# A change to a kernel

A Trainium2 kernel in raw Bass. Each change is traced through the code before it is run; then its result is given, and at the end why.

## The inputs

From the reference program:

~~~python
kernel_name = 'mk_lm_tower_d1_tok_ids1024_r4_8096b7'
~~~

The reference program's inputs, by name, type and shape:

~~~text
x: int32 [32, 128]
L0_tok_emb_W: float32 [256, 64]
L0_tok_emb_b: float32 [256]
L0_tok_Wq: float32 [256, 256]
L0_tok_bq: float32 [256]
L0_tok_Wk: float32 [256, 256]
L0_tok_bk: float32 [256]
L0_tok_Wv: float32 [256, 256]
L0_tok_bv: float32 [256]
L0_tok_Wo: float32 [256, 256]
L0_tok_bo: float32 [256]
L0_attn_Wq: float32 [256, 256]
L0_attn_Wk: float32 [256, 256]
L0_attn_Wv: float32 [256, 256]
L0_attn_Wbeta: float32 [256, 16]
L0_attn_Wg: float32 [256, 256]
L0_attn_Wout: float32 [256, 256]
L0_attn_ln_g: float32 [256]
L0_attn_ln_b: float32 [256]
L0_ffn_gate_w: float32 [32, 256]
L0_ffn_gate_b: float32 [32]
L0_ffn_w1: float32 [32, 257, 1024]
L0_ffn_w2: float32 [32, 1025, 256]
~~~

## The kernel

This version passes the check below. Parts that the changes do not touch are left out, as marked.

~~~python
import concourse.bass as bass
from concourse import mybir
from contextlib import ExitStack
F32 = mybir.dt.float32
I32 = mybir.dt.int32
ALU = mybir.AluOpType
ACT = mybir.ActivationFunctionType
AX = mybir.AxisListType
P = 128
B, T = 32, 128
E, C = 256, 64
H, D = 16, 16
X, HID, TOPK = 32, 1024, 8
KT = E // P
PAIRS = B // 2
HP = H // 2
GB = P // H
QB = P // X
QUADS = B // QB
NPROJ = 4 * E + H
HT = HID // P
EPS = 1e-5
BIG = 1e30
START = 16
class Chain:
    def __init__(self, eng, sem):
        self.eng, self.sem, self.base, self.k, self.i, self.per, self.first = eng, sem, 0, 0, None, 0, 0
# ... lines 28 to 31 left out
    def link(self, ins):
        self.k += 1
        ins.then_inc(self.sem, 1)
        self.eng.wait_ge(self.sem, self.value())
    def enter(self, i, per, first=0):
        self.base, self.k, self.i, self.per, self.first = self.base + self.k, 0, i, per, first
# ... lines 38 to 40 left out
def tower(nc, a, out):
    with ExitStack() as life:
        sems = {}
        fresh = []
        def sem(name):
            assert name not in sems, name
            sems[name] = life.enter_context(nc.semaphore(name))
            if "chain" not in name:
                fresh.append(sems[name])
            return sems[name]
        def sb(ctx, name, shape, dt=F32, side=None):
            return ctx.enter_context(nc.sbuf_tensor(name, shape, dt, **({"side": side} if side else {})))
        def pb(ctx, name, width):
            return ctx.enter_context(nc.psum_tensor(name, [P, width], F32))
# ... lines 55 to 59 left out
        m["rec_out"] = nc.dram_tensor("rec_out", [B, E, T], F32, kind="Internal").ap()
# ... lines 61 to 63 left out
        for name, shape in (("w_out", [P, KT, E]), ("ln_gb", [P, 2, KT]), ("gb", [P, 1])):
            m[name] = sb(life, name, shape)
        tables = life.enter_context(ExitStack())
        m["h_tab"] = sb(tables, "h_tab", [P, PAIRS, E], side="right")
        m["g_tab"] = sb(tables, "g_tab", [P, PAIRS, E], side="right")
        m["onehot"] = sb(tables, "onehot", [P, PAIRS, T], side="right")
        m["ao"] = [sb(tables, f"ao{i}", [P, QB, KT, T], side="right") for i in range(2)]
# ... lines 71 to 80 stand in the diff
            recurrence(nc, a, m, sem, lambda n, s, d=F32: sb(mid, n, s, d), lambda n, w: pb(mid, n, w))
        held.close()
        for name, shape in (("h2", [P, B, E]), ("picked", [P, QUADS, T]), ("merged", [P, KT, X, B]),
                            ("b1_sb", [X, HID]), ("b2_sb", [X, E])):
            m[name] = sb(life, name, shape)
        weights = life.enter_context(ExitStack())
        m["w1_sb"] = [sb(weights, "w1_sb0", [P, QB, KT, HID])]
# ... lines 88 to 106 left out
def inverse_root(nc, ch, x, y, t):
    ch.link(nc.vector.tensor_scalar(t.bitcast(I32), x.bitcast(I32), 1, None, ALU.logical_shift_right))
    ch.link(nc.vector.tensor_scalar(y.bitcast(I32), t.bitcast(I32), -1.0, float(0x5F3759DF), ALU.mult, ALU.add))
    for _ in range(3):
        ch.link(nc.vector.scalar_tensor_tensor(t, y, -0.5, y, ALU.mult, ALU.mult))
        ch.link(nc.vector.tensor_tensor(t, t, x, ALU.mult))
        ch.link(nc.vector.scalar_tensor_tensor(y, t, 1.5, y, ALU.add, ALU.mult))
def bcast_rows(vec, parts=P):
    return vec.partition_broadcast(parts)
def token_attention(nc, a, m, sem, sb):
# ... lines 117 to 119 left out
    w_nat = sb("w_nat", [P, 4, KT, E])
    w_t = sb("w_t", [P, 4, KT, E])
    bqk = sb("bqk", [P, 2, KT])
    bv_b, bo_b = sb("bv_b", [P, E]), sb("bo_b", [P, E])
    tok = sb("tok", [P, PAIRS, T], I32)
    cid = sb("cid", [P, 1])
    col_head = sb("col_head", [P, GB])
    row_half = sb("row_half", [P, 2])
    ident64 = sb("ident64", [P, C])
    cnt, stats6, same_half = m["cnt"], m["stats6"], m["same_half"]
    cnt1, absent = sb("cnt1", [P, PAIRS]), sb("absent", [P, PAIRS])
    log_diag = sb("log_diag", [P, PAIRS, C])
    logc = sb("logc", [P, PAIRS, C])
    emb_t = sb("emb_t", [P, KT, P])
    q_t = sb("q_t", [P, KT, P])
    k_t = sb("k_t", [P, KT, C])
    k_heads = sb("k_heads", [P, KT, GB, C])
    v_tab = sb("v_tab", [P, E])
    v_pair = sb("v_pair", [P, HP, 2, D])
    base = sb("base", [P, E])
    score = sb("score", [P, H, C])
# ... lines 141 to 179 stand in the diff
            pch.link(nc.gpsimd.memset(ident[:], 0.0))
            pch.link(nc.gpsimd.affine_select(out=ident[:], in_=ident[:], compare_op=ALU.not_equal, fill=1.0,
                                             base=0, pattern=[[-1, P]], channel_multiplier=1))
            for s in range(2):
                pch.link(nc.gpsimd.iota(cid[s * C:(s + 1) * C], pattern=[[0, 1]], base=0, channel_multiplier=1,
                                        allow_small_or_imprecise_dtypes=True))
            pch.link(nc.gpsimd.memset(m["mhalf"][:], -0.5))
            for s in range(2):
                pch.link(nc.gpsimd.memset(row_half[s * C:(s + 1) * C, s:s + 1], 1.0))
                pch.link(nc.gpsimd.memset(row_half[s * C:(s + 1) * C, 1 - s:2 - s], 0.0))
            pch.link(nc.gpsimd.memset(col_head[:], 1.0))
            pch.link(nc.gpsimd.affine_select(out=col_head[:], in_=col_head[:], compare_op=ALU.is_ge, fill=0.0,
# ... lines 192 to 208 stand in the diff
                                                   None, ALU.add)
            last.then_inc(emb_ok, 1)
            dve.wait_ge(masks, START + 1)
            dve.wait_ge(ld_x, START + 32)
# ... lines 213 to 219 stand in the diff
                                               float(D) ** -0.5, ALU.add, ALU.mult)
            last.then_inc(q_ok, 1)
            for k in range(KT):
# ... lines 223 to 235 stand in the diff
            nc.vector.tensor_tensor(v_pair[:], v_tab[:].rearrange("p (g s d) -> p g s d", s=2, d=D),
                                    half.unsqueeze(3).broadcast_to([P, HP, 2, D]), ALU.mult)
# ... lines 238 to 253 stand in the diff
                                     start=ki == 0, stop=ki == KT - 1)
            for ko in range(KT):
                for ki in range(KT):
                    last = nc.tensor.matmul(ps[4][:, 2 * P + ko * C:2 * P + (ko + 1) * C],
# ... lines 258 to 278 stand in the diff
        logit = [sbx(f"logit{i}", [P, H, C]) for i in range(2)]
        prob = [sbx(f"prob{i}", [P, H * C]) for i in range(2)]
        prob_t = [sbx(f"prob_t{i}", [P, HP, P]) for i in range(2)]
        half = [sbx(f"half{i}", [P, H, C // 2]) for i in range(2)]
        quarter = [sbx(f"quarter{i}", [P, H, C // 4]) for i in range(2)]
        den = [sbx(f"den_h{i}", [P, H]) for i in range(2)]
        rden = [sbx(f"rden_h{i}", [P, H]) for i in range(2)]
# ... lines 286 to 295 left out
        def par(name):
            return [sem(f"{name}{i}") for i in range(2)]
        sc_ok, lg_ok, ex_ok, hf_ok, dn_ok, rd_ok, rr_ok, rs_mm, rs_ok = (
# ... lines 299 to 301 left out
        TURNS = PAIRS // 2
# ... lines 303 to 305 left out
        def turns(work, enter=None):
# ... lines 307 to 311 left out
        def run(eng, work, enter=None, leave=None):
            prefix = turns(work)
            next(prefix)
            with eng.Fori(2, TURNS) as t:
                if enter:
                    enter(t)
                for s in range(2):
                    work(*pairs(t, s, range(4)))
            if leave:
# ... lines 321 to 329 stand in the diff
                pool.wait_ge(ex_ok[s], START + i)
                nc.gpsimd.tensor_tensor(logit[s][:], score[:],
                                        logc[:, bass.ds(2 * i + s, 1)].broadcast_to([P, H, C]), ALU.add)\
                    .then_inc(sc_ok[s], 1)
            def partial_sums(i, s):
                p = prob[s][:].rearrange("p (h c) -> p h c", c=C)
                pool.wait_ge(ex_ok[s], START + i + 1)
                pool.wait_ge(rd_ok[s], START + i)
                nc.gpsimd.tensor_tensor(half[s][:], p[:, :, 0:C // 2], p[:, :, C // 2:], ALU.add).then_inc(hf_ok[s], 1)
# ... lines 339 to 348 left out
        def _(dve):
            ch = Chain(dve, sem("v_chain1"))
            def softmax_input(i, s):
# ... lines 352 to 354 left out
                nc.vector.tensor_tensor(logit[s][:], logit[s][:], top.unsqueeze(2).broadcast_to([P, H, C]),
                                        ALU.subtract).then_inc(lg_ok[s], 1)
            def denominators(i, s):
# ... lines 358 to 360 left out
                nc.vector.reciprocal(rden[s][:], den[s][:]).then_inc(rd_ok[s], 1)
            def normalise(i, s):
# ... lines 363 to 365 left out
                nc.vector.tensor_tensor(cx_t[s][:].rearrange("p k c -> p (k c)"), ps_c[s][:, 0:E],
                                        r_sp[s][:].rearrange("p k c -> p (k c)"), ALU.mult).then_inc(cx_ok[s], 1)
            def output(i, s):
                dve.wait_ge(y_mm[s], START + i + 1)
                dve.wait_ge(h_ok[s], START + i)
                nc.vector.tensor_tensor(yrow[s][:], ps_y[s][:, 0:E], base[:], ALU.add).then_inc(y_ok[s], 1)
# ... lines 372 to 385 left out
        def _(act):
            def exponential(i, s):
# ... lines 388 to 390 left out
                nc.scalar.activation(prob[s][:], logit[s][:].rearrange("p h c -> p (h c)"),
                                     ACT.Exp).then_inc(ex_ok[s], 1)
            def copy_prob(i, s):
                act.wait_ge(pt_mm[s], START + i + 1)
                act.wait_ge(cx_mm[s], START + i)
                nc.scalar.copy(prob_t[s][:].rearrange("p g c -> p (g c)"), ps_t[:]).then_inc(pt_ok[s], 1)
            def repeat_inverse(i, s):
                act.wait_ge(rd_ok[s], START + i + 1)
                act.wait_ge(rs_mm[s], START + i)
                nc.scalar.copy(r_rep[s][:], rden[s][:].unsqueeze(2).broadcast_to([P, H, D])).then_inc(rr_ok[s], 1)
            def copy_spread(i, s):
                act.wait_ge(rs_mm[s], START + i + 1)
                act.wait_ge(cx_ok[s], START + i)
                nc.scalar.copy(r_sp[s][:].rearrange("p k c -> p (k c)"), ps_c[s][:, E:2 * E]).then_inc(rs_ok[s], 1)
            def keep_row(i, s):
# ... lines 406 to 415 stand in the diff
                    repeat_inverse(*p1)
                if p3:
                    keep_row(*p3)
            run(nc.scalar, work)
        @block.tensor
        def _(pe):
# ... lines 422 to 435 left out
            def spread(i, s):
                pe.wait_ge(rr_ok[s], START + i + 1)
                pe.wait_ge(rs_ok[s], START + i)
                for k in range(KT):
                    last = nc.tensor.transpose(ps_c[s][:, E + k * P:E + (k + 1) * P],
                                               r_rep[s][:, k * GB:(k + 1) * GB].rearrange("p h d -> p (h d)"), ident[:])
                last.then_inc(rs_mm[s], 1)
# ... lines 443 to 447 left out
                                            start=k == 0, stop=k == KT - 1)
                last.then_inc(y_mm[s], 1)
            def work(p0, p1, p2, p3):
                if p1:
# ... lines 452 to 461 stand in the diff
TV = 2 * PAIRS
HB = E // KT // D
IB = 4
UT = 2 * IB * T
# ... lines 466 to 472 stand in the diff
    ex2 = sb("ex2", [P, PAIRS])
    mean_row, var_row = sb("mean_row", [P, PAIRS]), sb("var_row", [P, PAIRS])
    mean_b = sb("mean_b", [P, PAIRS])
# ... lines 476 to 490 stand in the diff
        ps_qk = [ctx.enter_context(nc.psum_tensor(f"ps_qk{i}", [P, 2 * E], F32)) for i in range(2)]
        ps_vg = [ctx.enter_context(nc.psum_tensor(f"ps_vg{i}", [P, 2 * E], F32)) for i in range(2)]
# ... lines 493 to 508 stand in the diff
            mean_r, var_r = mean_row[:], var_row[:]
            nc.vector.tensor_scalar(wn[:], cnt[:], 1.0 / T, None, ALU.mult)
            ch.link(row_statistics(nc, ch, stats6[:], mean_r, var_r, dm[:], 0.0))
            nc.vector.tensor_tensor(wm[:, 0], wn[:], mean_r, ALU.mult).then_inc(w_ok, 1)
            dve.wait_ge(sum_mm, START + 1)
            ch.link(nc.vector.tensor_tensor(dm[:], mean_r, ps[0][:, 0:PAIRS], ALU.subtract))
            ch.link(nc.vector.tensor_tensor(ex2[:], dm[:], dm[:], ALU.mult))
            ch.link(nc.vector.tensor_tensor(ex2[:], ex2[:], var_r, ALU.add))
            nc.vector.tensor_tensor(wm[:, 1], wn[:], ex2[:], ALU.mult).then_inc(w_ok, 1)
            nc.vector.tensor_copy(mean_b[:], ps[0][:, 0:PAIRS])
            dve.wait_ge(sum_mm, START + 2)
# ... lines 520 to 523 left out
            nc.vector.scalar_tensor_tensor(shift_b[:], mean_b[:], -1.0, rstd[:, 0], ALU.mult, ALU.mult)\
                .then_inc(sh_ok, 1)
            def rows(i, s):
                r = 2 * i + s
                dve.wait_ge(xt_mm[s], START + i)
                nc.vector.tensor_scalar(x1[s][:].unsqueeze(1), h_tab[:, bass.ds(r, 1)], mean_row[:, bass.ds(r, 1)],
                                        rstd[:, 1, bass.ds(r, 1)], ALU.subtract, ALU.mult).then_inc(x_ok[s], 1)
            def values(i, s):
                r = 2 * i + s
# ... lines 533 to 569 stand in the diff
                step(i, ahead=False)
        @block.scalar
        def _(act):
            def copy_rows(i, s):
                act.wait_ge(xt_mm[s], START + i + 1)
                act.wait_ge(vg_mm[s], START + i)
                nc.scalar.copy(x1_t[s][:].rearrange("p k c -> p (k c)"), ps_x[s][:, 0:E]).then_inc(xt_ok[s], 1)
            def activations(i, s):
# ... lines 578 to 589 stand in the diff
                h = h_tab[:, bass.ds(r, 1)].rearrange("p o e -> p (o e)")
                nc.scalar.activation(h, h, ACT.Identity, bias=shift_b[:, bass.ds(r, 1)], scale=rstd[:, 0, bass.ds(r, 1)])
            def step(i, ahead=True):
                for s in range(2):
# ... lines 594 to 598 left out
            act.wait_ge(sh_ok, START + 1)
# ... lines 600 to 605 left out
        def _(pe):
            for n in range(2):
                pe.wait_ge(w_ok, START + n + 1)
                nc.tensor.matmul(ps[n][:, 0:PAIRS], same_half[:], wm[:, n], start=True, stop=True).then_inc(sum_mm, 1)
            pe.wait_ge(ld_a, START + 16 * 5)
            def transpose_rows(i, s):
                pe.wait_ge(x_ok[s], START + i + 1)
                pe.wait_ge(xt_ok[s], START + i)
                for k in range(KT):
                    last = nc.tensor.transpose(ps_x[s][:, k * P:(k + 1) * P], x1[s][:, k * P:(k + 1) * P], ident[:])
                last.then_inc(xt_mm[s], 1)
            def project(i, s):
                pe.wait_ge(xt_ok[s], START + i + 1)
                pe.wait_ge(raw_ok[s], START + i)
# ... lines 620 to 622 left out
                last.then_inc(qk_mm[s], 1)
                pe.wait_ge(bt_ok[s], START + i)
                pe.wait_ge(vg_free[s], START + i)
# ... lines 626 to 629 left out
                last.then_inc(vg_mm[s], 1)
# ... lines 631 to 633 left out
                    if ahead:
                        transpose_rows(i + 1, s)
            for s in range(2):
                transpose_rows(0, s)
# ... lines 638 to 643 stand in the diff
            i, n = i + 1, n - 2 * UN
        while n < 0:
            i, n = i - 1, n + 2 * UN
        self.i, self.n = i, n
        self.u = 2 * UN * i + n
        self.pair, self.s = 2 * i + n // UN, n // UN
        self.v = 4 * i + n // 4
        self.k, self.block = n // 4 % 2, n % 4
        self.first = n % UN == 0
def recurrence(nc, a, m, sem, sb, pb):
    ident, onehot, tab, sel, rec_out = m["ident"], m["onehot"], m["tab"], m["sel"], m["rec_out"]
# ... lines 655 to 667 left out
    TURNS = PAIRS // 2
    with ExitStack() as ctx:
        block = ctx.enter_context(nc.Block())
        (k_ok, st_ok, q_mm, q_ok, x_mm, u_mm, a_ok, t_dve, t_pool, t_act, sc_ok, rd_ok, sm_ok, oe_ok) = (
            sem(n) for n in ("rk_ok", "rst_ok", "rq_mm", "rq_ok", "rx_mm", "ru_mm", "ra_ok", "rt_dve", "rt_pool",
                             "rt_act", "rsc_ok", "rrd_ok", "rsm_ok", "roe_ok"))
# ... lines 674 to 700 left out
        def _(pool):
            def readout(i, n):
# ... lines 703 to 705 left out
                if x.first:
                    pool.wait_ge(q_ok, START + x.pair + 1)
                nc.gpsimd.tensor_tensor(read[n % 2][:], state[n % 4][:].rearrange("p (b i t) -> p b i t", b=2, i=IB),
                                        q_pos[x.s][:, :, x.k].unsqueeze(2).broadcast_to([P, 2, IB, T]), ALU.mult)\
                    .then_inc(rd_ok, 1)
            def late_updates(i, n):
# ... lines 712 to 715 left out
                nc.gpsimd.tensor_tensor(out, feat, k_feat.rearrange("p (h j) -> p h j", j=D).unsqueeze(1)
                                        .broadcast_to([P, D // 2, HB, D]), ALU.mult).then_inc(t_pool, 1)
# ... lines 718 to 727 left out
        def _(act):
            def statics(i, n):
# ... lines 730 to 732 left out
                act.wait_ge(q_mm, START + x.pair - 1)
                nc.scalar.copy(hot[x.s][:].unsqueeze(1), onehot[:, bass.ds(x.pair, 1)])
                nc.scalar.copy(q_st[x.s][:].unsqueeze(1), tab[:, bass.ds(x.pair, 1), 0]).then_inc(st_ok, 1)
            def queries(i, n):
                x = Unit(i, n)
                act.wait_ge(q_mm, START + x.pair + 1)
                act.wait_ge(rd_ok, START + x.u - UN)
                nc.scalar.copy(q_pos[x.s][:], ps_x[:].rearrange("p (b w) -> p b w", b=2)[:, :, 0:KT * T]
                               .rearrange("p b (k t) -> p b k t", k=KT)).then_inc(q_ok, 1)
            def factors(i, n):
                x = Unit(i, n)
                act.wait_ge(x_mm, START + x.u + 1)
                act.wait_ge(sc_ok, START + x.u - 1)
                nc.scalar.activation(fac[n % 2][:].rearrange("p (n t) -> p n t", t=T)[:, :, 1:],
                                     ps_x[:].rearrange("p (n t) -> p n t", t=T)[:, :, 1:],
                                     ACT.Copy, bias=1.0, scale=-1.0).then_inc(a_ok, 1)
            def outputs(i, n):
                x = Unit(i, n)
                act.wait_ge(sm_ok, START + 4 * x.v + 4)
                if not (isinstance(x.v, int) and x.v < 2):
                    act.wait_ge(o_st[x.k], START + 64 * x.pair)
                nc.scalar.copy(osb[x.k][:], ps_o[:, x.k * 256:(x.k + 1) * 256].rearrange("p (b t) -> p b t", b=2))\
                    .then_inc(oe_ok, 1)
            def mirror(i, n):
# ... lines 757 to 759 left out
                nc.scalar.copy(rows[:, D // 2:, :, 0:D // 2],
                               rows[:, 0:D // 2, :, D // 2:].rearrange("p j h i -> p i h j")).then_inc(t_act, 1)
            def turn(i, first=False, last=False):
                for n in range(2 * UN):
                    if n % UN == 1 and not (last and n > UN):
                        statics(i, n - 1 + UN)
                    if not (last and n == 2 * UN - 1):
                        if n % UN == UN - 1:
                            queries(i, n + 1)
                        factors(i, n + 1)
                    if n % 4 == 1 and not (first and n == 1):
                        outputs(i, n - 5)
# ... lines 772 to 779 stand in the diff
                turn(i)
            turn(TURNS - 1, last=True)
            outputs(TURNS - 1, 2 * UN - 4)
        @block.vector
        def _(dve):
            ch = Chain(dve, sem("v_chain4"))
            def tables(i, n, piece):
                x = Unit(i, n)
                which, half = ((0, 0), (1, 0), (0, 1))[piece]
                dve.wait_ge(k_ok, START + x.pair + 1)
# ... lines 790 to 796 left out
            def scan(i, n):
                x = Unit(i, n)
                dve.wait_ge(a_ok, START + x.u + 1)
                dve.wait_ge(u_mm, START + x.u + 1)
                dve.wait_ge(rd_ok, START + x.u - 3)
                nc.vector.tensor_tensor_scan(state[n % 4][:], fac[n % 2][:], ps_u[n % 2][:], 0.0, ALU.mult, ALU.add)\
                    .then_inc(sc_ok, 1)
            def turn(i, last=False):
                for n in range(2 * UN):
                    scan(i, n)
                    if n % 4 < 3 and not (last and n >= 2 * UN - 4):
# ... lines 808 to 815 stand in the diff
        @block.tensor
        def _(pe):
            def keys(i, n):
                x = Unit(i, n)
                pe.wait_ge(t_dve, START + 3 * x.v)
                nc.tensor.matmul(ps_k[:], ident[:],
                                 tab[:, bass.ds(x.pair, 1), 1].rearrange("p o c -> p (o c)"),
                                 start=True, stop=True).then_inc(k_ok, 1)
            def expand(dst, col, stationary, pos):
                last = None
                for b in range(2):
                    rows = slice(b * C, (b + 1) * C)
# ... lines 828 to 837 stand in the diff
            def updates(i, n):
                x = Unit(i, n)
                if x.block == 0:
                    pe.wait_ge(t_dve, START + 3 * x.v + 2)
                if x.block == 2:
                    pe.wait_ge(t_pool, START + x.v + 1)
                pe.wait_ge(sc_ok, START + x.u - 1)
# ... lines 845 to 859 stand in the diff
                last.then_inc(x_mm, 1)
            def sums(i, n):
                x = Unit(i, n)
                pe.wait_ge(rd_ok, START + x.u + 1)
# ... lines 864 to 870 left out
            def turn(i, first=False, last=False):
                for n in range(2 * UN):
                    if not (last and n == 2 * UN - 1):
                        if n % UN == UN - 1:
                            queries(i, n + 1)
# ... lines 876 to 891 stand in the diff
            turn(TURNS - 1, last=True)
            for n in range(2 * UN - 2, 2 * UN):
                sums(TURNS - 1, n)
def table_views(m, dst, x, which, half):
    rows = slice(half * D // 2, (half + 1) * D // 2)
    feat = m["tab"][:, bass.ds(x.pair, 1), 2 + which, x.k * P:(x.k + 1) * P].rearrange("p o (h i) -> p i (o h)", i=D)
    return (dst[x.k][:, rows].rearrange("p i (h j) -> p i h j", j=D),
            feat[:, rows].unsqueeze(3).broadcast_to([P, D // 2, HB, D]))
def load_output_constants(eng, a, m, done):
# ... lines 901 to 905 left out
    for j in range(QB):
        eng.dma_start(m["gb"][j * X:(j + 1) * X], a["L0_ffn_gate_b"].unsqueeze(1)).then_inc(done, 16)
# ... lines 908 to 910 left out
def recurrent_outputs(nc, a, m, sem, sb, replace_tables):
# ... lines 912 to 934 left out
    with ExitStack() as ctx:
# ... lines 936 to 949 left out
        pch, ch = Chain(nc.gpsimd, sem("p_chain1")), Chain(nc.vector, sem("v_chain5"))
# ... lines 951 to 953 left out
        def sync_program(sp, tail):
# ... lines 955 to 962 left out
            for k in range(KT):
                sp.wait_ge(o_st[k], START + 64 * PAIRS)
# ... lines 965 to 977 left out
        def gpsimd_program(pool, tail):
            def first_root(q):
# ... lines 980 to 982 left out
                nc.gpsimd.tensor_tensor(shift[:], neg[:], rs[:, 0], ALU.mult).then_inc(o_pow, 1)
# ... lines 984 to 992 left out
        def scalar_program(act, tail):
            def copy_picks(q):
                act.wait_ge(o_pt, START + q + 1)
                nc.scalar.copy(pm_t[:], ps_m[:, 0:P]).then_inc(o_ptok, 1)
            def copy_sums(q):
                act.wait_ge(o_mm, START + q + 1)
                nc.scalar.copy(msb[:], ps_m[:, 0:E]).then_inc(o_mmc, 1)
# ... lines 1000 to 1048 left out
            if not tail:
                nc.scalar.preload_act_table(ACT.Exp)
                act.wait_ge(o_gwt, START + 1)
                nc.scalar.copy(gw_t[:], ps_l[:, 0:KT * X].rearrange("p (k x) -> p k x", k=KT)).then_inc(o_gwt_ok, 1)
                act.wait_ge(o_w, START + 16 * 8)
            each_step(tail, work)
        def vector_program(dve, tail):
# ... lines 1056 to 1062 left out
            def input_statistics(q):
# ... lines 1064 to 1067 left out
                nc.vector.tensor_scalar(ve[:, 0], mv[:, 0, :, 1], EPS, None, ALU.add).then_inc(o_bn, 1)
            def h2_statistics(q):
                dve.wait_ge(o_hc, START + q + 1)
                statistics(h2[:, QB * q:QB * (q + 1)], 1)
                nc.vector.tensor_scalar(ve[:, 1], mv[:, 1, :, 1], EPS, None, ALU.add).then_inc(o_bn2, 1)
# ... lines 1073 to 1079 left out
            def gate(q):
# ... lines 1081 to 1083 left out
                nc.vector.tensor_tensor(y, y, ps_h[:], ALU.mult).then_inc(o_y, 1)
            def softmax_input(q):
                dve.wait_ge(o_lg, START + q + 1)
                ch.link(nc.vector.tensor_scalar(lg[:], ps_l[:, 0:T], gb[:, 0:1], None, ALU.add))
                nc.vector.tensor_reduce(nmx[:], lg[:], AX.X, ALU.max, negate=True).then_inc(o_nm, 1)
            def pick(q):
# ... lines 1090 to 1096 left out
                nc.vector.scalar_tensor_tensor(picked[:, q], rep[:], 0.0, pr[:], ALU.is_lt, ALU.mult).then_inc(o_pm, 1)
# ... lines 1098 to 1233 left out
def load_w1(eng, a, x, h, dst, done):
    eng.dma_start(dst[:, :, h],
                  a["L0_ffn_w1"][bass.ds(x, QB), 0:E].rearrange("x (p k) n -> k p x n", k=KT)[h]).then_inc(done[h], 16)
# ... lines 1237 to 1241 left out
def experts(nc, a, m, sem, sb):
# ... lines 1243 to 1245 left out
    sel = [sb(f"sel{s}", [X, QB, B]) for s in range(2)]
# ... lines 1247 to 1249 left out
    with ExitStack() as ctx:
# ... lines 1251 to 1257 left out
        TURNS = X // QB // 2
        @block.scalar
        def _(act):
            def operands(i, s):
# ... lines 1262 to 1264 left out
                nc.scalar.copy(sel[s][:], ident[0:X, bass.ds(QB * q, QB)].unsqueeze(2)
                               .broadcast_to([X, QB, B])).then_inc(mq_ok, 1)
# ... lines 1267 to 1279 left out
        def _(sp):
            m["start"](sp)
            def store(q):
                sp.wait_ge(eo_ok, START + q + 1)
                sp.dma_start(exp_out[:, bass.ds(QB * q, QB)].rearrange("b x e -> x b e"),
                             eo[:, bass.ds(q, 1)].rearrange("p i e -> p (i e)")).then_inc(eo_st, 16)
# ... lines 1286 to 1307 left out
        def _(dve):
            with nc.vector.Fori(0, TURNS) as i:
                for s in range(2):
# ... lines 1311 to 1316 left out
                    nc.vector.tensor_copy(eo[:, bass.ds(2 * i + s, 1)], ps_2[s][:, 0:E].unsqueeze(1)).then_inc(eo_ok, 1)
# ... lines 1318 to 1369 left out
def combine(nc, m, sem, out):
    h2, picked, exp_out = m["h2"], m["picked"], m["exp_out"]
    with ExitStack() as ctx:
        def sbx(n, s):
            return ctx.enter_context(nc.sbuf_tensor(n, s, F32))
# ... lines 1375 to 1380 left out
        def par(name):
            return [sem(f"{name}{i}") for i in range(2)]
        f_mm, f_add, f_out = (par(n) for n in ("z_mm", "z_add", "z_out"))
        f_ld = sem("z_ld")
        TURNS = QUADS // 2
# ... lines 1386 to 1444 left out
~~~

## The check

Each version is built for the chip and then run in the instruction-level simulator with its race detector on. The run must end, and the outputs must be finite and agree with the reference within bounds. A version can fail by a data race, a semaphore race, a deadlock, NaN or inf, wrong values, a read of memory that it has not written, or a refusal by the build. The simulator fills memory that was never written with NaN and refuses most reads of bytes that still belong to an earlier tile.

## Change 1, to the kernel above

~~~diff
--- before.py
+++ after.py
@@ -71,10 +71,14 @@
         m["sel"] = sb(tables, "sel", [P, 4, 32], side="right")
         for name, shape in (("cnt", [P, PAIRS]), ("stats6", [P, PAIRS, 6]), ("same_half", [P, P]), ("gw", [X, E])):
             m[name] = sb(tables, name, shape, side="right")
+        held = life.enter_context(ExitStack())
+        m["w_all"] = sb(held, "w_all", [P, KT, NPROJ])
         with ExitStack() as front:
             token_attention(nc, a, m, sem, lambda n, s, d=F32: sb(front, n, s, d))
-        held = life.enter_context(ExitStack())
         m["tab"] = sb(held, "tab", [P, PAIRS, 4, E])
+        for name, shape in (("newton", [P, 4 * H]), ("norm2", [P, 2, 2 * H]), ("rnorm", [P, 2, 2 * H]),
+                            ("sq", [P, 2, 2 * H, D]), ("beta", [P, PAIRS, H])):
+            m[name] = sb(held, name, shape)
         with ExitStack() as front:
             recurrent_inputs(nc, a, m, sem, lambda n, s, d=F32: sb(front, n, s, d))
         with ExitStack() as mid:
@@ -141,39 +145,51 @@
     with ExitStack() as ctx:
         ps = [ctx.enter_context(nc.psum_tensor(f"s_ps{i}", [P, 512], F32)) for i in range(8)]
         block = ctx.enter_context(nc.Block())
-        ld_w, ld_e, ld_x = sem("ld_w"), sem("ld_e"), sem("ld_x")
-        iota_done, masks, mset = sem("iota_done"), sem("masks"), sem("mset")
-        w_tp, w_cp = sem("w_tp"), sem("w_cp")
+        ld_w = [sem(f"ld_w{n}") for n in range(4)]
+        ld_e, ld_bq, ld_bv, ld_x = (sem(n) for n in ("ld_e", "ld_bq", "ld_bv", "ld_x"))
+        masks, w_tp, w_cp = sem("masks"), sem("w_tp"), sem("w_cp")
         emb_ok, q_mm, q_ok, k_ok = (sem(n) for n in ("emb_ok", "q_mm", "q_ok", "k_ok"))
         s_mm, e_tp, c_dg, c_mm, c1_ok, ln_ok = (sem(n) for n in ("s_mm", "e_tp", "c_dg", "c_mm", "c1_ok", "ln_ok"))
         vch = sem("v_chain0")
         @block.sync
         def _(sp):
-            m["start"](sp)
+            def weights(n):
+                w = ("L0_tok_Wq", "L0_tok_Wk", "L0_tok_Wv", "L0_tok_Wo")[n]
+                sp.dma_start(w_nat[:, n], a[w].rearrange("(k p) i -> p k i", p=P)).then_inc(ld_w[n], 16)
+            for n in range(2):
+                weights(n)
             for s in range(2):
                 src = a["x"].rearrange("(r s) t -> s r t", s=2)[s]
                 sp.dma_start(tok[s * C:(s + 1) * C], src.partition_broadcast(C)).then_inc(ld_x, 16)
-            for n, w in enumerate(("L0_tok_Wq", "L0_tok_Wk", "L0_tok_Wv", "L0_tok_Wo")):
-                sp.dma_start(w_nat[:, n], a[w].rearrange("(k p) i -> p k i", p=P)).then_inc(ld_w, 16)
+            for n in range(2, 4):
+                weights(n)
+            m["start"](sp)
         @block.scalar
         def _(act):
             act.dma_start(emb_w[:], a["L0_tok_emb_W"].rearrange("(k p) c -> p k c", p=P)).then_inc(ld_e, 16)
             act.dma_start(emb_bc[:], a["L0_tok_emb_b"].rearrange("(k p) -> p k", p=P), allow_slow_non_contiguous=True).then_inc(ld_e, 16)
-            act.dma_start(bqk[:, 0], a["L0_tok_bq"].rearrange("(k p) -> p k", p=P), allow_slow_non_contiguous=True).then_inc(ld_e, 16)
-            act.dma_start(bqk[:, 1], a["L0_tok_bk"].rearrange("(k p) -> p k", p=P), allow_slow_non_contiguous=True).then_inc(ld_e, 16)
-            act.dma_start(bv_b[:], bcast_rows(a["L0_tok_bv"])).then_inc(ld_e, 16)
-            act.dma_start(bo_b[:], bcast_rows(a["L0_tok_bo"])).then_inc(ld_e, 16)
-            for n in range(4):
+            act.dma_start(bqk[:, 0], a["L0_tok_bq"].rearrange("(k p) -> p k", p=P), allow_slow_non_contiguous=True).then_inc(ld_bq, 16)
+            act.dma_start(bqk[:, 1], a["L0_tok_bk"].rearrange("(k p) -> p k", p=P), allow_slow_non_contiguous=True).then_inc(ld_bq, 16)
+            act.dma_start(bv_b[:], bcast_rows(a["L0_tok_bv"])).then_inc(ld_bv, 16)
+            act.dma_start(bo_b[:], bcast_rows(a["L0_tok_bo"])).then_inc(ld_bv, 16)
+            nc.scalar.preload_act_table(ACT.Ln)
+            def copy_weights(n):
                 act.wait_ge(w_tp, START + n + 1)
                 nc.scalar.copy(w_t[:, n], ps[n][:].rearrange("p (k o) -> p k o", k=KT)).then_inc(w_cp, 1)
+            for n in range(2):
+                copy_weights(n)
             act.wait_ge(c1_ok, START + 1)
             nc.scalar.activation(cnt1[:], cnt1[:], ACT.Ln).then_inc(ln_ok, 1)
-            for k in range(KT):
-                act.wait_ge(s_mm, START + k + 1)
-                nc.scalar.copy(score[:, k * GB:(k + 1) * GB], ps[2 + k][:].rearrange("p (h c) -> p h c", c=C))
+            for n in range(2, 4):
+                copy_weights(n)
+            act.wait_ge(ln_ok, START + 1)
+            nc.scalar.preload_act_table(ACT.Exp)
             for k in range(2):
                 act.wait_ge(c_mm, START + k + 1)
                 nc.scalar.copy(logc[:, k * PAIRS // 2:(k + 1) * PAIRS // 2], ps[6 + k][:].rearrange("p (r c) -> p r c", c=C))
+            for k in range(KT):
+                act.wait_ge(s_mm, START + k + 1)
+                nc.scalar.copy(score[:, k * GB:(k + 1) * GB], ps[k][:].rearrange("p (h c) -> p h c", c=C))
         @block.gpsimd
         def _(pool):
             pch = Chain(pool, sem("p_chain0"))
@@ -192,17 +208,17 @@
                                              base=0, pattern=[[-D, GB]], channel_multiplier=1))
             pch.link(nc.gpsimd.affine_select(out=col_head[:], in_=col_head[:], compare_op=ALU.is_ge, fill=0.0,
                                              base=D - 1, pattern=[[D, GB]], channel_multiplier=-1))
-            pch.link(nc.gpsimd.memset(m["sel"][:], 0.0))
-            for q in range(4):
-                pch.link(nc.gpsimd.tensor_copy(m["sel"][:, q].rearrange("p (h q) -> p h q", q=4)[:, :, q], col_head[:]))
             pch.link(nc.gpsimd.memset(same_half[:], 0.0))
             for s in range(2):
                 pch.link(nc.gpsimd.memset(same_half[s * C:(s + 1) * C, s * C:(s + 1) * C], 1.0))
             nc.gpsimd.tensor_tensor(ident64[:], ident[:, 0:C], ident[:, C:P], ALU.add).then_inc(masks, 1)
+            pch.link(nc.gpsimd.memset(m["sel"][:], 0.0))
+            for q in range(4):
+                pch.link(nc.gpsimd.tensor_copy(m["sel"][:, q].rearrange("p (h q) -> p h q", q=4)[:, :, q], col_head[:]))
         @block.vector
         def _(dve):
             ch = Chain(dve, vch)
-            dve.wait_ge(ld_e, START + 96)
+            dve.wait_ge(ld_e, START + 32)
             for k in range(KT):
                 for s in range(2):
                     last = nc.vector.tensor_scalar(emb_t[:, k, s * C:(s + 1) * C], emb_w[:, k], emb_bc[:, k:k + 1],
@@ -213,7 +229,12 @@
             ch.link(nc.vector.tensor_scalar(onehot[:], tok[:], cid[:, 0:1], None, ALU.is_equal))
             ch.link(nc.vector.reduce_sum(cnt[:], onehot[:], AX.X))
             nc.vector.tensor_scalar(cnt1[:], cnt[:], 1.0, None, ALU.max).then_inc(c1_ok, 1)
-            nc.vector.tensor_scalar(absent[:], cnt[:], 1.0, 0.0, ALU.subtract, ALU.min)
+            ch.link(nc.vector.tensor_scalar(absent[:], cnt[:], 1.0, 0.0, ALU.subtract, ALU.min))
+            dve.wait_ge(ln_ok, START + 1)
+            ch.link(nc.vector.scalar_tensor_tensor(cnt1[:], absent[:], BIG, cnt1[:], ALU.mult, ALU.add))
+            nc.vector.tensor_tensor(log_diag[:], ident64[:].unsqueeze(1).broadcast_to([P, PAIRS, C]),
+                                    cnt1[:].unsqueeze(2).broadcast_to([P, PAIRS, C]), ALU.mult).then_inc(c_dg, 1)
+            dve.wait_ge(ld_bq, START + 32)
             dve.wait_ge(q_mm, START + 1)
             for k in range(KT):
                 last = nc.vector.tensor_scalar(q_t[:, k], ps[4][:, k * P:(k + 1) * P], bqk[:, 0, k:k + 1],
@@ -223,13 +244,9 @@
                 ch.link(nc.vector.tensor_scalar(k_t[:, k], ps[4][:, 2 * P + k * C:2 * P + (k + 1) * C],
                                                 bqk[:, 1, k:k + 1], None, ALU.add))
             for k in range(KT):
-                last = nc.vector.tensor_tensor(k_heads[:, k], k_t[:, k].unsqueeze(1).broadcast_to([P, GB, C]),
-                                               col_head[:].unsqueeze(2).broadcast_to([P, GB, C]), ALU.mult)
-            last.then_inc(k_ok, 1)
-            dve.wait_ge(ln_ok, START + 1)
-            ch.link(nc.vector.scalar_tensor_tensor(cnt1[:], absent[:], BIG, cnt1[:], ALU.mult, ALU.add))
-            nc.vector.tensor_tensor(log_diag[:], ident64[:].unsqueeze(1).broadcast_to([P, PAIRS, C]),
-                                    cnt1[:].unsqueeze(2).broadcast_to([P, PAIRS, C]), ALU.mult).then_inc(c_dg, 1)
+                nc.vector.tensor_tensor(k_heads[:, k], k_t[:, k].unsqueeze(1).broadcast_to([P, GB, C]),
+                                        col_head[:].unsqueeze(2).broadcast_to([P, GB, C]), ALU.mult).then_inc(k_ok, 1)
+            dve.wait_ge(ld_bv, START + 32)
             dve.wait_ge(e_tp, START + 1)
             ch.link(nc.vector.tensor_tensor(v_tab[:], ps[5][:, 0:E], bv_b[:], ALU.add))
             half = row_half[:].unsqueeze(1)
@@ -238,16 +255,18 @@
             ch.link(nc.vector.tensor_tensor(base[:], ps[5][:, E:2 * E], bo_b[:], ALU.add))
         @block.tensor
         def _(pe):
-            pe.wait_ge(masks, START + 1)
-            for n in range(4):
-                pe.wait_ge(ld_w, START + 16 * 4)
+            def transpose_weights(n):
+                pe.wait_ge(ld_w[n], START + 16)
                 for ki in range(KT):
                     for ko in range(KT):
                         last = nc.tensor.transpose(ps[n][:, ki * E + ko * P:ki * E + (ko + 1) * P],
                                                    w_nat[:, n, ko, ki * P:(ki + 1) * P], ident[:])
                 last.then_inc(w_tp, 1)
+            pe.wait_ge(masks, START + 1)
+            for n in range(2):
+                transpose_weights(n)
             pe.wait_ge(emb_ok, START + 1)
-            pe.wait_ge(w_cp, START + 4)
+            pe.wait_ge(w_cp, START + 2)
             for ko in range(KT):
                 for ki in range(KT):
                     nc.tensor.matmul(ps[4][:, ko * P:(ko + 1) * P], w_t[:, 0, ki, ko * P:(ko + 1) * P], emb_t[:, ki],
@@ -258,21 +277,24 @@
                                             w_t[:, 1, ki, ko * P:(ko + 1) * P], emb_t[:, ki, 0:C],
                                             start=ki == 0, stop=ki == KT - 1)
             last.then_inc(q_mm, 1)
+            for n in range(2, 4):
+                transpose_weights(n)
+            pe.wait_ge(c_dg, START + 1)
+            for k in range(2):
+                nc.tensor.matmul(ps[6 + k][:], same_half[:],
+                                 log_diag[:, k * PAIRS // 2:(k + 1) * PAIRS // 2].rearrange("p r c -> p (r c)"),
+                                 start=True, stop=True).then_inc(c_mm, 1)
+            pe.wait_ge(q_ok, START + 1)
+            for k in range(KT):
+                pe.wait_ge(k_ok, START + k + 1)
+                nc.tensor.matmul(ps[k][:], q_t[:, k], k_heads[:, k].rearrange("p h c -> p (h c)"),
+                                 start=True, stop=True).then_inc(s_mm, 1)
+            pe.wait_ge(w_cp, START + 3)
             for ki in range(KT):
                 nc.tensor.matmul(ps[5][:, 0:E], emb_t[:, ki], w_t[:, 2, ki], start=ki == 0, stop=ki == KT - 1)
             for k in range(KT):
                 last = nc.tensor.transpose(ps[5][:, E + k * P:E + (k + 1) * P], emb_t[:, k], ident[:])
             last.then_inc(e_tp, 1)
-            pe.wait_ge(q_ok, START + 1)
-            pe.wait_ge(k_ok, START + 1)
-            for k in range(KT):
-                nc.tensor.matmul(ps[2 + k][:], q_t[:, k], k_heads[:, k].rearrange("p h c -> p (h c)"),
-                                 start=True, stop=True).then_inc(s_mm, 1)
-            pe.wait_ge(c_dg, START + 1)
-            for k in range(2):
-                nc.tensor.matmul(ps[6 + k][:], same_half[:],
-                                 log_diag[:, k * PAIRS // 2:(k + 1) * PAIRS // 2].rearrange("p r c -> p (r c)"),
-                                 start=True, stop=True).then_inc(c_mm, 1)
     with ExitStack() as ctx:
         def sbx(n, s):
             return ctx.enter_context(nc.sbuf_tensor(n, s, F32))
@@ -321,9 +343,15 @@
                 leave()
             for _ in prefix:
                 pass
+        ld_a = sem("ld_a")
+        m["ld_a"] = ld_a
         @block.sync
         def _(sp):
             m["start"](sp)
+            w_all = m["w_all"]
+            for n, w in enumerate(("L0_attn_Wq", "L0_attn_Wk", "L0_attn_Wv", "L0_attn_Wg")):
+                sp.dma_start(w_all[:, :, n * E:(n + 1) * E], a[w].rearrange("(k p) o -> p k o", p=P)).then_inc(ld_a, 16)
+            sp.dma_start(w_all[:, :, 4 * E:], a["L0_attn_Wbeta"].rearrange("(k p) o -> p k o", p=P)).then_inc(ld_a, 16)
         @block.gpsimd
         def _(pool):
             def logits(i, s):
@@ -406,10 +434,10 @@
                 act.wait_ge(y_ok[s], START + i + 1)
                 nc.scalar.copy(h_tab[:, bass.ds(2 * i + s, 1)], yrow[s][:].unsqueeze(1)).then_inc(h_ok[s], 1)
             def work(p0, p1, p2, p3):
+                if p2:
+                    copy_spread(*p2)
                 if p1:
                     copy_prob(*p1)
-                if p2:
-                    copy_spread(*p2)
                 if p0:
                     exponential(*p0)
                 if p1:
@@ -452,10 +480,10 @@
                     context(*p1)
                 if p2:
                     project(*p2)
+                if p1:
+                    spread(*p1)
                 if p0:
                     transpose_prob(*p0)
-                if p1:
-                    spread(*p1)
             run(nc.tensor, work)
 UN = 8
 UNITS = PAIRS * UN
@@ -466,7 +494,7 @@
 def recurrent_inputs(nc, a, m, sem, sb):
     ident, h_tab, g_tab = m["ident"], m["h_tab"], m["g_tab"]
     cnt, stats6, same_half, tab = m["cnt"], m["stats6"], m["same_half"], m["tab"]
-    w_all = sb("w_all", [P, KT, NPROJ])
+    w_all, ld_a = m["w_all"], m["ld_a"]
     wn = sb("wn", [P, PAIRS])
     wm = sb("wm", [P, 2, PAIRS])
     dm = sb("dm", [P, PAIRS])
@@ -476,15 +504,12 @@
     varb = sb("varb", [P, 2, PAIRS])
     rstd = sb("rstd", [P, 2, PAIRS])
     shift_b = sb("shift_b", [P, PAIRS])
-    newton = sb("newton", [P, 4 * H])
-    norm2, rnorm = sb("norm2", [P, 2, 2 * H]), sb("rnorm", [P, 2, 2 * H])
-    sq = sb("sq", [P, 2, 2 * H, D])
+    newton, norm2, rnorm, sq, beta = (m[n] for n in ("newton", "norm2", "rnorm", "sq", "beta"))
     with ExitStack() as ctx:
         def sbx(n, s):
             return ctx.enter_context(nc.sbuf_tensor(n, s, F32))
         x1 = [sbx(f"x1_{i}", [P, E]) for i in range(2)]
         x1_t = [sbx(f"x1_t{i}", [P, KT, P]) for i in range(2)]
-        beta = [sbx(f"beta{i}", [P, H]) for i in range(2)]
         sig = [sbx(f"sig{i}", [P, E]) for i in range(2)]
         ps = [ctx.enter_context(nc.psum_tensor(f"st_ps{i}", [P, 512], F32)) for i in range(2)]
         ps_x = [ctx.enter_context(nc.psum_tensor(f"ps_x{i}", [P, 512], F32)) for i in range(2)]
@@ -493,16 +518,13 @@
         block = ctx.enter_context(nc.Block())
         def par(name):
             return [sem(f"{name}{i}") for i in range(2)]
-        ld_a, w_ok, sum_mm, sh_ok, rd_ok = (sem(n) for n in ("ld_a", "w_ok", "sum_mm", "sh_ok", "rd_ok"))
-        x_ok, xt_mm, xt_ok, qk_mm, vg_mm, raw_ok, bt_ok, sg_ok, vg_free, tb_ok = (
-            par(n) for n in ("x_ok", "xt_mm", "xt_ok", "qk_mm", "vg_mm", "raw_ok", "bt_ok", "sg_ok", "vg_free", "tb_ok"))
+        w_ok, sum_mm, sh_ok, rd_ok = (sem(n) for n in ("w_ok", "sum_mm", "sh_ok", "rd_ok"))
+        x_ok, xt_mm, xt_ok, qk_mm, vg_mm, raw_ok, bt_ok, sg_ok, vg_free = (
+            par(n) for n in ("x_ok", "xt_mm", "xt_ok", "qk_mm", "vg_mm", "raw_ok", "bt_ok", "sg_ok", "vg_free"))
         TURNS = PAIRS // 2
         @block.sync
         def _(sp):
             m["start"](sp)
-            for n, w in enumerate(("L0_attn_Wq", "L0_attn_Wk", "L0_attn_Wv", "L0_attn_Wg")):
-                sp.dma_start(w_all[:, :, n * E:(n + 1) * E], a[w].rearrange("(k p) o -> p k o", p=P)).then_inc(ld_a, 16)
-            sp.dma_start(w_all[:, :, 4 * E:], a["L0_attn_Wbeta"].rearrange("(k p) o -> p k o", p=P)).then_inc(ld_a, 16)
         @block.vector
         def _(dve):
             ch = Chain(dve, sem("v_chain3"))
@@ -533,37 +555,32 @@
                 dve.wait_ge(sg_ok[s], START + i + 1)
                 nc.vector.tensor_tensor(tab[:, bass.ds(r, 1), 3].rearrange("p o (h d) -> p (o h) d", d=D),
                                         ps_vg[s][:, 0:E].rearrange("p (h d) -> p h d", d=D),
-                                        beta[s][:].unsqueeze(2).broadcast_to([P, H, D]), ALU.mult)
+                                        beta[:, bass.ds(r, 1)].rearrange("p o h -> p (o h)").unsqueeze(2).broadcast_to([P, H, D]), ALU.mult)
                 nc.vector.tensor_tensor(g_tab[:, bass.ds(r, 1)], ps_vg[s][:, E:].unsqueeze(1), sig[s][:].unsqueeze(1),
                                         ALU.mult).then_inc(vg_free[s], 1)
             def norms(i):
                 for s in range(2):
                     dve.wait_ge(raw_ok[s], START + i + 1)
-                both = [v[:].rearrange("p s h -> p (s h)") for v in (norm2, rnorm)]
-                nc.vector.reduce_sum(both[0], sq[:].rearrange("p s h d -> p (s h) d"), AX.X).then_inc(rd_ok, 1)
+                nc.vector.reduce_sum(norm2[:].rearrange("p s h -> p (s h)"), sq[:].rearrange("p s h d -> p (s h) d"),
+                                     AX.X).then_inc(rd_ok, 1)
+            def roots(i):
                 dve.wait_ge(rd_ok, START + i + 1)
-                ch.link(nc.vector.tensor_scalar(both[0], both[0], 1e-24, None, ALU.max))
-                inverse_root(nc, ch, both[0], both[1], newton[:])
-            def table(i, s):
-                r = 2 * i + s
-                qk = tab[:, bass.ds(r, 1), 0:2].rearrange("p o j (h d) -> p (o j h) d", d=D)
-                ch.link(nc.vector.tensor_tensor(qk, qk, rnorm[:, s].unsqueeze(2).broadcast_to([P, 2 * H, D]), ALU.mult))
-                nc.vector.tensor_tensor(tab[:, bass.ds(r, 1), 2].rearrange("p o (h d) -> p (o h) d", d=D),
-                                        tab[:, bass.ds(r, 1), 1].rearrange("p o (h d) -> p (o h) d", d=D),
-                                        beta[s][:].unsqueeze(2).broadcast_to([P, H, D]), ALU.mult).then_inc(tb_ok[s], 1)
+                inverse_norms(nc, ch, m)
             def step(i, ahead=True):
                 for s in range(2):
                     values(i, s)
                     if ahead:
                         rows(i + 2, s)
                 norms(i)
-                for s in range(2):
-                    table(i, s)
+                if i is not TURNS - 1:
+                    roots(i)
+                    for s in range(2):
+                        ch.link(class_rows(nc, ch, m, 2 * i + s, s))
             for i in range(2):
                 for s in range(2):
                     rows(i, s)
             with nc.vector.Fori(0, TURNS - 2) as i:
-                ch.enter(i, 1 + 11 + 2)
+                ch.enter(i, 1 + 11 + 4)
                 step(i)
             ch.leave(TURNS - 2)
             for i in range(TURNS - 2, TURNS):
@@ -578,12 +595,13 @@
                 r = 2 * i + s
                 act.wait_ge(qk_mm[s], START + i + 1)
                 act.wait_ge(rd_ok, START + i)
-                act.wait_ge(tb_ok[s], START + i)
                 nc.scalar.square(sq[:, s], ps_qk[s][:].rearrange("p (h d) -> p h d", d=D))
                 nc.scalar.copy(tab[:, bass.ds(r, 1), 0:2].rearrange("p o j c -> p (o j c)"), ps_qk[s][:])\
                     .then_inc(raw_ok[s], 1)
                 act.wait_ge(vg_mm[s], START + i + 1)
-                nc.scalar.activation(beta[s][:], ps[s][:, 0:H], ACT.Sigmoid).then_inc(bt_ok[s], 1)
+                act.wait_ge(vg_free[s], START + i)
+                nc.scalar.activation(beta[:, bass.ds(r, 1)].rearrange("p o h -> p (o h)"), ps[s][:, 0:H], ACT.Sigmoid)\
+                    .then_inc(bt_ok[s], 1)
                 nc.scalar.activation(sig[s][:], ps_vg[s][:, E:], ACT.Sigmoid).then_inc(sg_ok[s], 1)
             def hidden_rows(i, s):
                 r = 2 * i + s
@@ -638,6 +656,18 @@
             with nc.tensor.Fori(0, TURNS - 1) as i:
                 step(i)
             step(TURNS - 1, ahead=False)
+def inverse_norms(nc, ch, m):
+    both = [m[n][:].rearrange("p s h -> p (s h)") for n in ("norm2", "rnorm")]
+    ch.link(nc.vector.tensor_scalar(both[0], both[0], 1e-24, None, ALU.max))
+    inverse_root(nc, ch, both[0], both[1], m["newton"][:])
+def class_rows(nc, ch, m, r, s):
+    tab, rnorm = m["tab"], m["rnorm"]
+    qk = tab[:, bass.ds(r, 1), 0:2].rearrange("p o j (h d) -> p (o j h) d", d=D)
+    ch.link(nc.vector.tensor_tensor(qk, qk, rnorm[:, s].unsqueeze(2).broadcast_to([P, 2 * H, D]), ALU.mult))
+    beta = m["beta"][:, bass.ds(r, 1)].rearrange("p o h -> p (o h)")
+    return nc.vector.tensor_tensor(tab[:, bass.ds(r, 1), 2].rearrange("p o (h d) -> p (o h) d", d=D),
+                                   tab[:, bass.ds(r, 1), 1].rearrange("p o (h d) -> p (o h) d", d=D),
+                                   beta.unsqueeze(2).broadcast_to([P, H, D]), ALU.mult)
 class Unit:
     def __init__(self, i, n):
         while n >= 2 * UN:
@@ -772,8 +802,8 @@
                     if n % 4 == 2 and not (last and n > 2 * UN - 4):
                         mirror(i, n + 2)
             statics(0, 0)
+            factors(0, 0)
             queries(0, 0)
-            factors(0, 0)
             mirror(0, 0)
             turn(0, first=True)
             with nc.scalar.Fori(1, TURNS - 1) as i:
@@ -808,8 +838,12 @@
                         tables(i, n - n % 4 + 4, n % 4)
             for f in fac:
                 ch.link(nc.vector.memset(f[:].rearrange("p (n t) -> p n t", t=T)[:, :, 0], 0.0))
-            for piece in range(3):
+            for piece in (0, 1, 2):
                 tables(0, 0, piece)
+            inverse_norms(nc, ch, m)
+            for s in range(2):
+                last = class_rows(nc, ch, m, PAIRS - 2 + s, s)
+            ch.link(last)
             with nc.vector.Fori(0, TURNS - 1) as i:
                 turn(i)
             turn(TURNS - 1, last=True)
@@ -828,10 +862,10 @@
                     last = nc.tensor.matmul(dst[:, b * 512 + col * T:b * 512 + (col + 1) * T], stationary[rows],
                                             pos[rows], start=True, stop=True)
                 return last
-            def queries(i, n):
+            def queries(i, n, opening=False):
                 x = Unit(i, n)
                 pe.wait_ge(st_ok, START + x.pair + 1)
-                pe.wait_ge(a_ok, START + x.u)
+                pe.wait_ge(a_ok, START + x.u + opening)
                 for k in range(KT):
                     last = expand(ps_x, k, q_st[x.s][:, k * P:(k + 1) * P], hot[x.s])
                 last.then_inc(q_mm, 1)
@@ -845,15 +879,17 @@
                 for ii in range(IB):
                     last = expand(ps_u[n % 2], ii, utab[x.k][:, IB * x.block + ii], hot[x.s])
                 last.then_inc(u_mm, 1)
-            def factors(i, n):
+            def factors(i, n, opening=False):
                 x = Unit(i, n)
                 if x.block % 2 == 0:
                     pe.wait_ge(t_dve, START + 3 * x.v + (3 if x.block else 1))
                 if x.block == 2:
                     pe.wait_ge(t_act, START + x.v + 1)
-                if x.first:
+                if opening and x.first:
+                    pe.wait_ge(st_ok, START + x.pair + 1)
+                elif opening or x.first:
                     pe.wait_ge(q_ok, START + x.pair + 1)
-                else:
+                if not x.first:
                     pe.wait_ge(a_ok, START + x.u)
                 for ii in range(IB):
                     last = expand(ps_x, ii, xtab[x.k][:, IB * x.block + ii], hot[x.s])
@@ -876,16 +912,16 @@
                             updates(i, n + 1)
                             factors(i, n + 1)
                         else:
-                            factors(i, n + 1)
+                            factors(i, n + 1, opening=first and n == 0)
                             updates(i, n + 1)
                     if n % UN == 3 and not (last and n > UN):
                         keys(i, n - 3 + UN)
                     if not (first and n < 2):
                         sums(i, n - 2)
             keys(0, 0)
-            queries(0, 0)
+            factors(0, 0, opening=True)
             updates(0, 0)
-            factors(0, 0)
+            queries(0, 0, opening=True)
             turn(0, first=True)
             with nc.tensor.Fori(1, TURNS - 1) as i:
                 turn(i)
~~~

### Trace

1. Hunks in order.
- `tower`: `w_all` moves into `held`, opened before token attention. `newton`, `norm2`, `rnorm`, `sq` and a full `beta` [P,PAIRS,H] join `held` after `tab`.
- Token setup: `ld_w` becomes four semaphores; `ld_e` splits into `ld_e`, `ld_bq`, `ld_bv`; `m["start"](sp)` moves last on sync; table preloads are added.
- Gpsimd: `sel` is built after the `masks` increment.
- Vector: the count logarithm moves ahead of q/k; `k_ok` counts per k.
- Tensor: weights are transposed two and two; scores go to `ps[0..1]`.
- Token loop: loads of `w_all` on `ld_a`; `copy_spread` before `copy_prob`; `spread` before `transpose_prob`.
- `recurrent_inputs`: `tb_ok` is removed, a `vg_free` wait is added, and turn 7's roots are deferred.
- `recurrence`: the deferred work is done on Vector; the opening order becomes factors, updates, queries.

2. Does the moved start break the counts? Its body is left out. Waits such as `act.wait_ge(q_mm, START + x.pair - 1)` show START as an offset of 16. In the old code the scalar queue's `ld_e` DMAs already incremented with nothing ordering them after `m["start"](sp)`, which an overwriting start could not survive on every schedule, so start reads as additive. Totals: `ld_w[n]` 16+16=32 against `START + 16`; `ld_x` 16+32=48 against `START + 32`; `ld_e`, `ld_bq` and `ld_bv` likewise 48. Each wait needs every contribution, which meets the Trainium skill's DMA rule that only the full count means landed data. No instruction on sync before start waits on anything, so start is reached.

3. Setup, Vector. `ld_e` at 48 covers `emb_w` and `emb_bc`, the only data `emb_t` reads. `cnt1` goes to Scalar by `c1_ok` and comes back by `ln_ok`; `absent` is now linked before `scalar_tensor_tensor`, and that op is linked before `log_diag`. `bqk` is covered by `dve.wait_ge(ld_bq, START + 32)`, the row biases by `ld_bv`. `k_t` is linked before `k_heads`.
Is there a cycle? Scalar copies weights 0 and 1 (needing `w_tp` 17, 18, which need `masks` and `ld_w`), then waits `c1_ok`, which needs only loads and masks. Tensor waits `emb_ok` and `w_cp` 18, both before Ln. Vector's `ln_ok` wait therefore ends, and `q_mm` follows. No cycle.

4. Setup banks. `ps[0]` and `ps[1]` are reused for scores: Scalar's reads of them ended by `pe.wait_ge(w_cp, START + 2)`. `ps[2]`, `ps[3]` take weights 2 and 3 only. `ps[4]` is read by Vector while Tensor writes banks 2, 3, 6, 7, which are other banks. `ps[5]` needs `w_t[:,2]`, covered by `w_cp` 19. `w_t[:,3]` is copied before the block ends. Scalar waits `c_mm` before `s_mm`, the order in which Tensor issues them. All consistent.

5. Masks. `same_half`, `col_head`, `cid`, `row_half` are linked before the `ident64` op that increments `masks`; only `sel` follows, and its printed consumer is `recurrence`, a later block. Its copies read the linked `col_head`. Closed.

6. Token loop, step j. Tensor: context(j-1), project(j-2), spread(j-1), transpose_prob(j). Scalar: copy_spread(j-2), copy_prob(j-1), exponential(j), repeat_inverse(j-1), keep_row(j-3).
Could spread(j-1) ahead of transpose_prob(j) close a cycle? It needs `rr_ok`(j-1), from Scalar in step j after exponential(j). Of Scalar's earlier work in that step, copy_spread(j-2) needs `rs_mm` from Tensor step j-1 and copy_prob(j-1) needs `pt_mm` from Tensor step j-1. `rd_ok`(j-1) comes through pool's partial sums of prob(j-1). None needs transpose_prob(j). Vector's `work` is left out; with normalise(j-2) needing `rs_ok` and `cx_mm` of j-2, and output needing project (before spread on Tensor), no printed edge turns back.
Bank `ps_c[s]` keeps context, then spread; spread still waits `rs_ok`, and `copy_spread` and `normalise` still follow `rs_mm` and `rs_ok`. No new reader overlaps.

7. `w_all` loads. `ld_a` is created before the sync program, so start can include it. The bytes belong to `held`, outside `front`, and Tensor waits `START + 16 * 5` = 96: 16 plus five DMAs. Scalar and Vector do not read it in printed lines. Closed.

8. `tb_ok` removed. It protected per-parity beta, `sq` and `sig`. Beta now has one row per pair, so nothing is overwritten. `sq` is held by `act.wait_ge(rd_ok, START + i)`, the previous reduce. `sig[s]` is read by the product that increments `vg_free[s]`, and Scalar now waits `vg_free` at `START + i`. `class_rows` reads beta after `values` waited `sg_ok`, an increment later on the same Scalar stream; the Trainium skill gives ScalarE as strict FIFO.
Chain count per loop trip: 1 max, 11 in `inverse_root` (2+3·3), 4 in two `class_rows`: 16, equal to `1 + 11 + 4`. Trips 0..5, then 6 with roots; at 7 `i is not TURNS - 1` compares the Python integer 7 with 7, so norms run without roots and `class_rows`.

9. Deferred rows. `norm2` for turn 7 survives in `held`; `inverse_norms` and `class_rows` for pairs 14 and 15 run on Vector before its loop, and `ch.link(last)` closes them.
Can another engine read those rows early? `keys` for pair 14 waits `START + 3 * x.v` with v=28: 84 table increments, of which only 3 precede the deferred work. `statics` for pair 14 waits `q_mm` START+13; Tensor's earlier updates and factors by then wait `t_dve` far above 3. Late pool tables follow the same progress. Early readers use pairs 0 and 1, other bytes. Ordered.

10. Recurrence opening. Tensor: keys(0); factors(0) waits `t_dve` 17 and `st_ok` 17, writes both banks of `ps_x`; updates(0) waits `t_dve` 18; queries(0, opening) waits `a_ok` 17, Scalar's evacuation of `ps_x`; factors(1, opening) waits `q_ok` 17 and `a_ok` 17.
Scalar: statics, factors(0) on `x_mm` 17, queries on `q_mm` 17, then mirror. These orders match.
The condition choosing between updates-first and factors-first in `turn` is `if n % UN == UN - 1:`; n=0 takes the `else` branch, so `opening` applies, and the expression `first and n == 0` stands there. At n=7, queries(8) waits `a_ok` 24, and factors(8) takes the `x.first` wait on `q_ok` 18. A middle turn keeps the old waits. Pool's first readout still waits `q_ok`.

11. Space in `recurrence`. Right side: 16384+16384+8192+8192+512+64+384+512+1024 = 51648. `tab` 65536. Other `held`: 8320+256+256+256+4096+1024 = 14208. Views imply for `mid`: xtab and utab 32768, state 16384, fac 8192, read 8192, hot 1024, q_st 2048, q_pos 4096, osb 2048 = 74752. With `w_out`, `ln_gb`, `gb`, `ident` and `mhalf` near 2644, the sum is about 208788 bytes. The Trainium skill gives about 208 KiB usable, 212992. About 4.2 KB remains, but allocations are partly left out, so this is a residual risk and not a finding.

12. Legality. Gpsimd gains no PSUM operand; beta slices step within the partition; the new Vector ops read SBUF from partition 0. Closed.

13. Weighing. No fault was found. The riskiest new access is the opening write of queries into `ps_x` after factors, closed by `pe.wait_ge(a_ok, START + x.u + opening)`, with factors(1) closed by `q_ok`. What remains open is SBUF room. The forecast is that the version passes.

Verdict before the run: it passes the check (chance of passing: 77 in 100).

### Result

The version passed the check. It also gave the right result on a Trainium2 chip.

## Why change 1 passed

A near version failed with a data race:

~~~text
RaceCondition: Single-core race (core 0)
READ(absent) without proper synchronization with prior op WRITE(absent) which is DVE instruction #8, but this READ is only synchronized with DVE instructions through #7.
Prior Instruction I-167 : DVE TensorScalarPtr out=[dt.float32@absent_set:[[16, 128], [1, 16]]] in=[dt.float32@cnt_set:[[16, 128], [1, 16]], 1, 0] op0=AluOpType.subtract reverse0=False op1=AluOpType.min reverse1=False apply_transpose=False is_tensor_scalar_addr=False is_scalar_tensor_tensor=False is_tensor_tensor_scan=False negate_second_output=False 
[cut]
~~~

From that version to this one:

~~~diff
--- before.py
+++ after.py
@@ -230,5 +230,5 @@
             ch.link(nc.vector.reduce_sum(cnt[:], onehot[:], AX.X))
             nc.vector.tensor_scalar(cnt1[:], cnt[:], 1.0, None, ALU.max).then_inc(c1_ok, 1)
-            nc.vector.tensor_scalar(absent[:], cnt[:], 1.0, 0.0, ALU.subtract, ALU.min)
+            ch.link(nc.vector.tensor_scalar(absent[:], cnt[:], 1.0, 0.0, ALU.subtract, ALU.min))
             dve.wait_ge(ln_ok, START + 1)
             ch.link(nc.vector.scalar_tensor_tensor(cnt1[:], absent[:], BIG, cnt1[:], ALU.mult, ALU.add))
~~~

The easiest place to break was the count logarithm, which the change moves ahead of the q and k work on Vector. `absent` is written by a `tensor_scalar` and then read by `scalar_tensor_tensor(cnt1[:], absent[:], BIG, ...)`, with, in the near version, only `dve.wait_ge(ln_ok, START + 1)` between them.

That wait orders `cnt1`, not `absent`: Scalar's Ln follows `c1_ok`, which the instruction before the `absent` write increments. In the kernel before the change the write was equally unlinked, but `ch.link` calls stood between it and the read, the first on `k_t`; each waits for a later Vector instruction's completion, and Vector executes in FIFO order.

The move takes those links away. The passing version writes `ch.link(nc.vector.tensor_scalar(absent[:], ...))`, so Vector waits for that completion before the read.

The near version differs in this line alone. Its message names the `absent` write as DVE instruction #8 and says the read is synchronized only through #7, which fits the `cnt1` maximum that increments `c1_ok`.

The deciding rule rests on the Trainium skill's VectorE page: the DRAIN after each DVE op does not make a same-engine read after write safe, so on Vector the read needs a wait or an explicit drain that covers the write. The message applies it to this pair. The passing version also gave the right result on a chip; the near version's chip behaviour is not run.

The trace in hindsight. Step 3 decided it: "`absent` is now linked before `scalar_tensor_tensor`" is the line the near version lacks, though step 13 ranked the opening queries as riskier. Step 11's "xtab and utab 32768" holds as an inference: `dst[x.k][:, rows]` with shape [P, D, HB·D] gives 16·8·16·4 = 8192 bytes per table, and two parities of two tables give 32768; what that step could not see is the left-out allocations, as it says itself. Steps 2 and 6 also rested on left-out lines: `m["start"]` and Vector's loop work. The pass settles that these, and the space, hold for this build.

To carry over. When a consumer on Vector is moved closer to an unlinked producer on the same engine, check that a completion wait covering that producer still stands between them; a wait on another engine covers only what was signalled before it.
